# A change to a kernel

A Trainium2 kernel in raw Bass. Each change is traced through the code before it is run; then its result is given, and at the end why.

## The inputs

From the reference program:

~~~python
kernel_name = 'mk_early_fusion_d1_tok_img768_r4_c99640'
~~~

The reference program's inputs, by name, type and shape:

~~~text
x: float32 [16, 3, 96, 96]
txt: float32 [16, 77, 192]
L0_tok_proj_w: float32 [192, 768]
L0_tok_proj_b: float32 [192]
L0_tok_cls_token: float32 [1, 1, 192]
L0_tok_pos_embedding: float32 [1, 37, 192]
L0_attn_qkv_w: float32 [576, 192]
L0_attn_qkv_b: float32 [576]
L0_attn_proj_w: float32 [192, 192]
L0_attn_proj_b: float32 [192]
L0_attn_gate_w: float32 [8, 192]
L0_attn_lora_a: float32 [8, 192, 8]
L0_attn_lora_b: float32 [8, 8, 576]
L0_ffn_input_ids: int32 [1, 512]
L0_ffn_gate_w: float32 [192, 8]
L0_ffn_gate_bias: float32 [8]
L0_ffn_w1: float32 [8, 192, 768]
L0_ffn_w2: float32 [8, 768, 192]
L0_ffn_w3: float32 [8, 192, 768]
L0_ffn_w1s: float32 [192, 768]
L0_ffn_w2s: float32 [768, 192]
L0_ffn_w3s: float32 [192, 768]
~~~

## The kernel

This version passes the check below. Parts that the changes do not touch are left out, as marked.

~~~python
from contextlib import ExitStack
import concourse.bass as bass
from concourse import mybir
F32 = mybir.dt.float32
U32 = mybir.dt.uint32
I32 = mybir.dt.int32
ALU = mybir.AluOpType
ACT = mybir.ActivationFunctionType
AX = mybir.AxisListType
B, NPATCH, NTXT, D = 16, 36, 77, 192
NEMB = NPATCH + 1
N = NEMB + NTXT
T = B * N
KP = 768
H, HD, NG, NJ = 12, 16, 3, 4
E, R, I = 8, 8, 768
DC = D // 2
LIMIT = 10.0
SILU_LIMIT = 9.999546021312976
EPS = 1e-5
SCALE = HD ** -0.5
QG = NG * 128
QOFF, KOFF, VOFF, LOFF = 0, QG, 2 * QG, 2 * QG + D
NLG = E * R + E
NWA = LOFF + NLG
VW = HD + 1
P = 128
PP = D - P
MOST = -(-T // P)
TILES = (2 * T + E * (P - 1)) // P
SPARE = TILES + 1 - -(-2 * T // P)
LOADS = TILES + 1
ROW = D + 2
ID, WT = D, D + 1
HALF = I // 2
KH = HALF // P
LATE = 4
ET = -(-B * NPATCH // P)
GB = 2
GE = GB * E
FILL = -(-(GB * N + P) // P)
REGION = -(-(T - GB * N + FILL * P) // P) * P
C_ID, C_TRI, C_ONE, C_IOTA = 0, P, P + N, 2 * P + N
C_J = C_IOTA + GE
C_T = C_J + E * MOST
C_TT = C_T + LOADS * E
C_POW = C_TT + LOADS
C_TOK = C_POW + 3
C_FILL = C_TOK + B
C_REG = C_FILL + 1
C_BIAS = C_REG + E
C_ALL = C_BIAS + GE
def load_expert(queue, w1, w2, w3, w13, wdn, done, e):
    for src, at in ((w1, 0), (w3, I)):
        queue.dma_start(w13[0:DC, bass.ds(e + 1, 1), :].rearrange("p a (c m) -> p (a c) m", c=2)[:, :, at:at + I],
                        src[bass.ds(e, 1)].rearrange("a (c p) i -> p (a c) i", c=2)).then_inc(done, 16)
    queue.dma_start(wdn[:, bass.ds(e + 1, 1), :].rearrange("p a (k d) -> p (a k) d", d=D),
                    w2[bass.ds(e, 1)].rearrange("a (k p) d -> p (a k) d", p=P)).then_inc(done, 16)
def program(nc, patches, txt, proj_w, pos_rows, small, wa, bqk, bv, out_w, gate_w, consts, w1, w2, w3, w1s, w2s, w3s,
            acc, xs, emb):
    with ExitStack() as ctx:
        def sb(name, shape, dt=F32):
            return ctx.enter_context(nc.sbuf_tensor(name, shape, dt))
        def sem(name):
            return ctx.enter_context(nc.semaphore(name))
# ... lines 66 to 70 left out
        def lend(k, rows_, size):
            part = (late13, late2)[k][0:rows_, used[k]:used[k] + size]
            used[k] += size
            assert used[k] <= LATE * (4 * I, (I // P) * D)[k]
            return part
# ... lines 76 to 79 left out
        patch_sb = lend(0, P, 6 * B * NPATCH).rearrange("p (k m) -> p k m", k=6)
        wa_sb = lend(1, P, 2 * NWA).rearrange("p (c n) -> p c n", c=2)
        pw_sb = lend(1, P, 6 * D).rearrange("p (k d) -> p k d", k=6)
        pr_sb = lend(1, P, ET * D).rearrange("p (k d) -> p k d", k=ET)
# ... lines 84 to 95 left out
        h2 = [sb(f"h2{s}", [N, D]) for s in range(2)]
# ... lines 97 to 104 left out
        rt = sb("rt", [N, 18, GE])
# ... lines 106 to 124 left out
        emb_sb = lend(0, P, ET * D).rearrange("p (k d) -> p k d", k=ET)
        last_rows = [[xh[0], xh[1]], [xin[0][0:N, :], xin[1][0:N, :]]]
        clsrow = small_sb[:, D:2 * D]
        ps = ctx.enter_context(nc.psum_tensor("ps", [P, 8, 512], F32))
        ident = cst[:, C_ID:C_ID + P]
        LG, U, Z, Z2, Q, SP, SC, A, AM, M1, M2, PICK, RANK, TMP, W0, W1, W2, W3 = range(18)
        def bank(b):
            return ps[:, b, :]
        const_in, wa_in, w_shared, w_in = (sem(x) for x in ("const_in", "wa_in", "w_shared", "w_in"))
        h_in = [sem(f"h_in{s}") for s in range(2)]
        emb_ps, emb_done, emb_out, cls_done, ones_done = (sem(x) for x in ("emb_ps", "emb_done", "emb_out", "cls_done", "ones_done"))
        xT_ps, lora_ps, hgT_ps, q_ps, k_ps, v_ps = (sem(x) for x in ("xT_ps", "lora_ps", "hgT_ps", "q_ps", "k_ps", "v_ps"))
        s_ps, pT_ps, pv_ps, oT_ps, proj_ps = (sem(x) for x in ("s_ps", "pT_ps", "pv_ps", "oT_ps", "proj_ps"))
        x2T_ps, logit_ps = sem("x2T_ps"), sem("logit_ps")
        bn1, mv1, veps, rstd1, xn_done, xT_done = (sem(x) for x in ("bn1", "mv1", "veps", "rstd1", "xn_done", "xT_done"))
        gmax, gexp, grcp, hg_done, hgT_done = (sem(x) for x in ("gmax", "gexp", "grcp", "hg_done", "hgT_done"))
        q_done, k_done, v_done = sem("q_done"), sem("k_done"), sem("v_done")
        smax, ssub, p_done, pT_done = (sem(x) for x in ("smax", "ssub", "p_done", "pT_done"))
        ssum, o_done, oT_done, h2_done = sem("ssum"), sem("o_done"), sem("oT_done"), sem("h2_done")
        bn2, mv2, rstd2, x2_done, x2T_done, row_done = (sem(x) for x in ("bn2", "mv2", "rstd2", "x2_done", "x2T_done", "row_done"))
        sum_done = sem("sum_done")
        acc_out = [sem(f"acc_out{s}") for s in range(2)]
# ... lines 147 to 150 left out
        copied, weighted, scat1, scat2 = sem("copied"), sem("weighted"), sem("scat1"), sem("scat2")
        tables, fill_done, fill_out, spare_out = sem("tables"), sem("fill_done"), sem("fill_out"), sem("spare_out")
# ... lines 153 to 158 left out
        @block.sync
        def _(sp):
            def load_h(n, s):
                sp.dma_start(h[s][0:1, :], clsrow).then_inc(h_in[s], 16)
                sp.dma_start(h[s][1:NEMB, :], emb[bass.ds(n * NPATCH, NPATCH), :]).then_inc(h_in[s], 16)
                sp.dma_start(h[s][NEMB:N, :], txt[bass.ds(n, 1)].rearrange("a t d -> (a t) d")).then_inc(h_in[s], 16)
            sp.dma_start(cst[:, :], consts[:, :]).then_inc(const_in, 16)
            sp.dma_start(small_sb[:, :], small[:, :]).then_inc(const_in, 16)
            sp.dma_start(pw_sb, proj_w[:, :, :]).then_inc(const_in, 16)
            sp.dma_start(patch_sb, patches[:, :, :]).then_inc(const_in, 16)
            sp.dma_start(pr_sb, pos_rows[:, :, :]).then_inc(const_in, 16)
            for dst, src in ((wa_sb, wa), (gw_sb[:, :, :], gate_w), (ow_sb[:, :, :], out_w)):
                sp.dma_start(dst, src[:, :, :]).then_inc(wa_in, 16)
            sp.dma_start(bqk_sb[:, :], bqk[:, :]).then_inc(wa_in, 16)
            sp.dma_start(bv_sb[:, :], bv[:, :]).then_inc(wa_in, 16)
            sp.wait_ge(emb_done, ET)
            full = B * NPATCH // P
            sp.dma_start(emb[0:full * P, :].rearrange("(k p) d -> p k d", p=P), emb_sb[:, 0:full, :]).then_inc(emb_out, 16)
            sp.dma_start(emb[full * P:, :], emb_sb[0:B * NPATCH - full * P, full, :]).then_inc(emb_out, 16)
            sp.wait_ge(cls_done, 1)
            sp.wait_ge(emb_out, 32)
            load_h(0, 0)
            load_h(1, 1)
            sp.wait_ge(fill_done, 3)
            sp.dma_start(xs[E * REGION:, :].rearrange("(t p) c -> p t c", p=P),
                         filler[:, :].unsqueeze(1).broadcast_to([P, SPARE, ROW])).then_inc(spare_out, 16)
            sp.dma_start(acc[T:T + P, :], filler[:, 0:D]).then_inc(spare_out, 16)
            def store_sum(n, s):
                sp.wait_ge(sum_done, n + 1)
                sp.dma_start(acc[bass.ds(n * N, N), :], h2[s][:, :]).then_inc(acc_out[s], 16)
            def step(n, s, before, more):
                if before:
                    store_sum(n - 1, 1 - s)
                if more:
                    sp.wait_ge(h2_done, n + 1)
                    load_h(n + 2, s)
# ... lines 195 to 202 left out
            for e in range(E):
                first = sp.value_load(ftab[0:1, e:e + 1], min_val=e * REGION, max_val=e * REGION + T - GB * N)
                sp.dma_start(xs[bass.ds(first, FILL * P), :].rearrange("(t p) c -> p t c", p=P),
                             filler[:, :].unsqueeze(1).broadcast_to([P, FILL, ROW])).then_inc(fill_out, 16)
            sp.wait_ge(proj_ps, B)
            sp.wait_ge(emb_out, 32)
            sp.wait_ge(w_in, 48 * (E - LATE))
            with sp.Fori(E - LATE, E) as e:
                load_expert(sp, w1, w2, w3, w13, wdn, w_in, e)
            store_sum(B - 1, 1)
            def load_tile(t, s):
                row = sp.value_load(rtab[0:1, bass.ds(t, 1)], min_val=0, max_val=E * REGION + (SPARE - 1) * P)
                weights_in = sp.value_load(wtab[0:1, bass.ds(t, 1)], min_val=48 * (E - LATE), max_val=48 * E)
                sp.wait_ge(w_in, weights_in)
                sp.nop(nofuse=True)
                if not (isinstance(t, int) and t < 2):
                    sp.wait_ge(rxT_ps, t - 1)
                    sp.wait_ge(meta_done, t - 1)
                sp.nop(nofuse=True)
                sp.dma_start(xin[s][:, :], xs[bass.ds(row, P), :]).then_inc(x_in[s], 16)
            sp.wait_ge(tables, 1)
            sp.wait_ge(spare_out, 32)
            sp.wait_ge(fill_out, 16 * E)
            sp.wait_ge(scat1, 16 * B)
            sp.wait_ge(scat2, 16 * B)
            sp.wait_ge(w_in, 48 * (E - LATE))
            load_tile(0, 0)
            load_tile(1, 1)
            with sp.Fori(1, LOADS // 2) as i:
                load_tile(2 * i, 0)
                load_tile(2 * i + 1, 1)
            load_tile(LOADS - 1, 0)
            sp.wait_ge(acc_out[0], 8 * B)
            sp.wait_ge(acc_out[1], 8 * B)
            sp.wait_ge(x_in[0], 8 * (LOADS + 1))
            sp.wait_ge(x_in[1], 8 * (LOADS - 1))
            sp.wait_ge(y_out, 16 * TILES)
        @block.tensor
        def _(pe):
            mm = nc.tensor.matmul
            pe.wait_ge(const_in, 80)
            for t in range(ET):
                w = min(P, B * NPATCH - t * P)
                for k in range(6):
                    mm(bank(t)[0:w, 0:D], patch_sb[:, k, t * P:t * P + w], pw_sb[:, k, :], start=(k == 0), stop=False)
                mm(bank(t)[0:w, 0:D], cst[0:1, C_ONE:C_ONE + w], small_sb[:, 0:D], start=False, stop=True)\
                    .then_inc(emb_ps, 1)
            def transpose_x(n, s):
                pe.wait_ge(xn_done, n + 1)
                nc.tensor.transpose(bank(2)[:, 0:N], xh[s][:, 0:P], ident[0:N, 0:N])
                nc.tensor.transpose(bank(2)[0:PP, N:2 * N], xh[s][:, P:D], ident[0:N, 0:N]).then_inc(xT_ps, 1)
            def lora_down(n, s):
                pe.wait_ge(xT_done, 2 * n + 2)
                out = bank(2)[0:N, 2 * N:2 * N + NLG]
                mm(out, xT1[s][:, 0, :], wa_sb[:, 0, LOFF:NWA], start=True, stop=False)
                mm(out, xT1[s][0:PP, 1, :], wa_sb[0:PP, 1, LOFF:NWA], start=False, stop=True).then_inc(lora_ps, 1)
            def transpose_hg(n, s):
                pe.wait_ge(hg_done, n + 1)
                nc.tensor.transpose(bank(2)[:, 0:N], xh[s][:, P:2 * P], ident[0:N, 0:N]).then_inc(hgT_ps, 1)
# ... lines 262 to 275 left out
            def scores(n, s):
                pe.wait_ge(q_done, n + 1)
                pe.wait_ge(k_done, n + 1)
                for half in range(2):
                    if half == 1:
                        pe.wait_ge(v_done, n + 1)
                    for g in range(NG):
                        for j in (2 * half, 2 * half + 1):
                            at = slice(32 * j, 32 * j + HD)
                            last = mm(bank(j)[0:N, g * N:(g + 1) * N], qT[s][at, g * N:(g + 1) * N],
                                      kT[s][at, g * N:(g + 1) * N], start=True, stop=True)
                    last.then_inc(s_ps, 1)
            def transpose_p(n, s, half):
                pe.wait_ge(p_done, 2 * n + half + 1)
                for a in range(6 * half, 6 * half + 6):
                    last = nc.tensor.transpose(bank(a // 3)[0:N, (a % 3) * N:(a % 3 + 1) * N],
                                               prob[s][:, a * N:(a + 1) * N], ident[0:N, 0:N])
                last.then_inc(pT_ps, 1)
# ... lines 294 to 309 left out
            def transpose_o(n, s):
                pe.wait_ge(o_done, n + 1)
                for c in range(2):
                    last = nc.tensor.transpose(bank(1)[0:DC, c * N:(c + 1) * N], o[s][:, c * DC:(c + 1) * DC],
                                               ident[0:N, 0:N])
                last.then_inc(oT_ps, 1)
            def project(n, s):
                pe.wait_ge(oT_done, n + 1)
                out = bank(3)[0:N, 0:D]
                mm(out, oT[s][0:DC, 0, :], ow_sb[0:DC, 0, :], start=True, stop=False)
                mm(out, oT[s][0:DC + 1, 1, :], ow_sb[0:DC + 1, 1, :], start=False, stop=True).then_inc(proj_ps, 1)
            def transpose_x2(n, s):
                pe.wait_ge(x2_done, n + 1)
                for c in range(2):
                    last = nc.tensor.transpose(bank(6)[0:DC, c * N:(c + 1) * N], x2[s][:, c * DC:(c + 1) * DC],
                                               ident[0:N, 0:N])
                last.then_inc(x2T_ps, 1)
            def route(n, s):
                pe.wait_ge(x2T_done, n + 1)
                for c in range(2):
                    last = mm(bank(6)[0:N, 2 * N:2 * N + E], x2T[s][:, c, :], gw_sb[:, c, :], start=(c == 0), stop=(c == 1))
                last.then_inc(logit_ps, 1)
            def rank(g, b):
                pe.wait_ge(picks, g + 1)
                mm(bank(b)[0:N, 0:GE], cst[0:N, C_TRI:C_TRI + N], rt[:, PICK, :], start=True, stop=True)
                mm(bank(b)[0:N, GE:2 * GE], cst[0:N, C_ONE:C_ONE + N], rt[:, PICK, :], start=True, stop=True)\
                    .then_inc(rank_ps, 1)
            def shared_in(n, s, half, up):
                for c in range(2):
                    at = c * 2 * I + up * I + half * HALF
                    last = mm(bank(4 + up)[0:N, 0:HALF], x2T[s][:, c, :], w13[0:DC, 0, at:at + HALF],
                              start=(c == 0), stop=(c == 1))
                last.then_inc((g_ps, u_ps)[up], 1)
            def shared_turn(n, half):
                pe.wait_ge(hh_done, 2 * n + half + 1)
                if half == 0:
                    pe.wait_ge(logit_done, n + 1)
                for k in range(KH):
                    last = nc.tensor.transpose(bank(6)[:, k * N:(k + 1) * N], hbuf[half][0:N, k * P:(k + 1) * P],
                                               ident[0:N, 0:N])
                last.then_inc(hT_ps, 1)
            def shared_down(n, half):
                pe.wait_ge(hT_done, 2 * n + half + 1)
                if half == 0 and not (isinstance(n, int) and n == 0):
                    pe.wait_ge(sum_done, n)
                for k in range(KH):
                    kk = half * KH + k
                    last = mm(bank(7)[0:N, 0:D], hT[half][:, k, 0:N], wdn[:, 0, kk * D:(kk + 1) * D],
                              start=(kk == 0), stop=(kk == I // P - 1))
                if half == 1:
                    last.then_inc(y_ps, 1)
            def step(n, s, before, after, ranks, ranked):
# ... lines 362 to 398 left out
                if ranks is not None:
                    rank(ranks, 5)
            pe.wait_ge(wa_in, 80)
            pe.wait_ge(ones_done, 6)
            pe.wait_ge(emb_done, ET)
            transpose_x(0, 0)
            lora_down(0, 0)
            transpose_hg(0, 0)
            qkv(0, 0)
            step(0, 0, False, True, None, None)
            pe.wait_ge(w_shared, 48)
            step(1, 1, True, True, None, None)
            step(2, 0, True, True, None, None)
# ... lines 412 to 431 left out
            def x_transpose(t, s, times):
                pe.wait_ge(x_in[s], times)
                for c in range(2):
                    last = nc.tensor.transpose(ps[0:DC, 7, c * P:(c + 1) * P], xin[s][:, c * DC:(c + 1) * DC], ident)
                last.then_inc(rxT_ps, 1)
            def gate_up(e, s, half, up):
                for c in range(2):
                    at = c * 2 * I + up * I + half * HALF
                    last = mm(ps[:, 2 * up + half, 0:HALF], xT[s][:, c, :], w13[0:DC, e, at:at + HALF],
                              start=(c == 0), stop=(c == 1))
                last.then_inc((rg_ps, ru_ps)[up], 1)
            def h_transpose(t, half):
                pe.wait_ge(rhh_done, 2 * t + half + 1)
                for k in range(KH):
                    last = nc.tensor.transpose(ps[:, 4 + half, k * P:(k + 1) * P], hbuf[half][:, k * P:(k + 1) * P], ident)
                last.then_inc(rhT_ps, 1)
            def down(t, e, half):
                pe.wait_ge(rhT_done, 2 * t + half + 1)
                if half == 0 and not (isinstance(t, int) and t == 0):
                    pe.wait_ge(y_done, t)
                for k in range(KH):
                    kk = half * KH + k
                    last = mm(ps[:, 6, 0:D], hT[half][:, k, :], wdn[:, e, kk * D:(kk + 1) * D],
                              start=(kk == 0), stop=(kk == I // P - 1))
                if half == 1:
                    last.then_inc(ry_ps, 1)
            def tile(t, s, e, e_before, times):
                pe.wait_ge(rxT_done, t + 1)
                gate_up(e, s, 0, 0)
                h_transpose(t - 1, 1)
                gate_up(e, s, 0, 1)
                down(t - 1, e_before, 1)
                x_transpose(t + 1, 1 - s, times)
                gate_up(e, s, 1, 0)
                h_transpose(t, 0)
                gate_up(e, s, 1, 1)
                down(t, e, 0)
            def experts(t, n):
                _, e = nc.values_load_multi_w_load_instructions(
                    etab[0:1, bass.ds(t, n)], engines=(mybir.EngineType.PE,), min_val=0, max_val=E,
                    skip_runtime_bounds_check_because="the router writes 1 to E")
                return e
            x_transpose(0, 0, 16)
            e0, = experts(0, 1)
            pe.wait_ge(rxT_done, 1)
            gate_up(e0, 0, 0, 0)
            gate_up(e0, 0, 0, 1)
            x_transpose(1, 1, 16)
            gate_up(e0, 0, 1, 0)
# ... lines 481 to 492 left out
        def _(act):
            cp = nc.scalar.copy
            act.wait_ge(const_in, 80)
            act.wait_ge(wa_in, 80)
            for src, at in ((w1s, 0), (w3s, I)):
                act.dma_start(w13[0:DC, 0, :].rearrange("p (c m) -> p c m", c=2)[:, :, at:at + I],
                              src.rearrange("(c p) i -> p c i", c=2)).then_inc(w_shared, 16)
            act.dma_start(wdn[:, 0, :].rearrange("p (k d) -> p k d", d=D),
                          w2s.rearrange("(k p) d -> p k d", p=P)).then_inc(w_shared, 16)
            def x_copies(n, s):
                act.wait_ge(xT_ps, n + 1)
                cp(xT1[s][:, 0, :], bank(2)[:, 0:N]).then_inc(xT_done, 1)
                cp(xT1[s][0:PP, 1, :], bank(2)[0:PP, N:2 * N]).then_inc(xT_done, 1)
            def gate_exp(n, s):
                act.wait_ge(gmax, n + 1)
                nc.scalar.activation(st[s][:, 20:20 + E], bank(2)[0:N, 2 * N + E * R:2 * N + NLG], ACT.Exp,
                                     bias=st[s][:, 16:17], accum_out=st[s][:, 17:18]).then_inc(gexp, 1)
            def hg_copy(n, s):
                act.wait_ge(hgT_ps, n + 1)
                cp(xT1[s][:, 1, :], bank(2)[:, 0:N]).then_inc(hgT_done, 1)
            def p_exp(n, s, half):
                act.wait_ge(ssub, 2 * n + half + 1)
                part = prob[s][:, half * 6 * N:(half + 1) * 6 * N]
                nc.scalar.activation(part, part, ACT.Exp, scale=SCALE).then_inc(p_done, 1)
            def pT_copy(n, s, half):
                act.wait_ge(pT_ps, 2 * n + half + 1)
                cp(probT[s][:, half * 6 * N:(half + 1) * 6 * N].rearrange("p (b m) -> p b m", b=2),
                   ps[0:N, 2 * half:2 * half + 2, 0:3 * N]).then_inc(pT_done, 1)
            def oT_copy(n, s):
                act.wait_ge(oT_ps, n + 1)
                cp(oT[s][0:DC, :, :].rearrange("p c n -> p (c n)"), bank(1)[0:DC, 0:2 * N]).then_inc(oT_done, 1)
            def x2T_copy(n, s):
                act.wait_ge(x2T_ps, n + 1)
                cp(x2T[s][:, :, :].rearrange("p c n -> p (c n)"), bank(6)[0:DC, 0:2 * N]).then_inc(x2T_done, 1)
            def shared_tanh(n, half):
                act.wait_ge(g_ps, 2 * n + half + 1)
                nc.scalar.activation(gbuf[half][0:N, :], bank(4)[0:N, 0:HALF], ACT.Tanh, scale=0.5).then_inc(act_done, 1)
            def shared_turned(n, half):
                act.wait_ge(hT_ps, 2 * n + half + 1)
                nc.scalar.activation(hT[half][:, :, 0:N], bank(6)[:, 0:KH * N].rearrange("p (k n) -> p k n", k=KH),
                                     ACT.Copy, scale=0.5).then_inc(hT_done, 1)
            def group_exp(g):
                act.wait_ge(absl, g + 1)
                nc.scalar.activation(rt[:, U, :], rt[:, TMP, :], ACT.Exp, scale=-1.0).then_inc(uexp, 1)
            def step(n, s, before, after, group):
# ... lines 538 to 577 left out
            shared_tanh(B - 1, 0)
            act.wait_ge(row_done, B)
            for k in range(GB):
                for c in range(2):
                    cp(last_rows[k][c][:, 0:WT], rows[:, B - GB + k, 0:WT]).then_inc(staged, 1)
            shared_tanh(B - 1, 1)
            shared_turned(B - 1, 0)
            shared_turned(B - 1, 1)
            nc.scalar.activation(st[0][0:1, 30:31], cst[0:1, 0:1], ACT.Silu)
            def silu(t, half):
                act.wait_ge(rg_ps, 2 * t + half + 1)
                nc.scalar.activation(gbuf[half][:, :], ps[:, half, 0:HALF], ACT.Silu).then_inc(silu_done, 1)
            def hT_copy(t, half):
                act.wait_ge(rhT_ps, 2 * t + half + 1)
                cp(hT[half][:, :, :].rearrange("p k n -> p (k n)"), ps[:, 4 + half, 0:HALF]).then_inc(rhT_done, 1)
            def xT_copy(t, s):
                act.wait_ge(rxT_ps, t + 1)
                cp(xT[s][:, :, :].rearrange("p c n -> p (c n)"), ps[0:DC, 7, 0:2 * P]).then_inc(rxT_done, 1)
            def tile(t, s):
                silu(t, 0)
                hT_copy(t - 1, 1)
                xT_copy(t + 1, 1 - s)
                silu(t, 1)
                hT_copy(t, 0)
# ... lines 602 to 612 left out
        def _(pool):
            pool.wait_ge(const_in, 80)
            def rstd_of(n, s, mv, at, done, count):
                pool.wait_ge(mv, n + 1)
                pool.tensor_tensor(st[s][:, at:at + 1], st[s][:, at - 1:at], cst[0:N, C_POW + 2:C_POW + 3],
                                   ALU.add).then_inc(veps, 1)
                pool.wait_ge(veps, count)
                pool.tensor_tensor(st[s][:, at + 1:at + 2], st[s][:, at:at + 1], cst[0:N, C_POW:C_POW + 1],
                                   ALU.pow).then_inc(done, 1)
# ... lines 622 to 636 left out
            def square_root(g):
                pool.wait_ge(softp, g + 1)
                pool.tensor_tensor(rt[:, SC, :], rt[:, SP, :], cst[0:N, C_POW + 1:C_POW + 2].broadcast_to([N, GE]),
                                   ALU.pow).then_inc(root, 1)
            def step(n, s, after, out, group):
                if after:
                    rstd_of(n + 1, 1 - s, mv1, 8, rstd1, 2 * n + 2)
                if out is not None:
                    scatter(out, s)
                rstd_of(n, s, mv2, 12, rstd2, 2 * n + 3 if after else 2 * n + 2)
                pool.wait_ge(x2_done, n + 1)
                pool.nop(nofuse=True)
                pool.tensor_copy(rows[:, bass.ds(n, 1), 0:D], x2[s][:, :].unsqueeze(1)).then_inc(row_done, 1)
                if group is not None:
                    square_root(group)
# ... lines 652 to 666 left out
            scatter(g - 1, 1)
            pool.wait_ge(fill_out, 16 * E)
            pool.wait_ge(slots, g + 1)
            pool.wait_ge(weights, g + 1)
# ... lines 671 to 678 left out
            def add_rows(t, s):
                pool.wait_ge(meta_done, t + 1)
                pool.nop(nofuse=True)
                pool.tensor_copy(idx[s][:, :], meta[:, bass.ds(t, 1), 0]).then_inc(idx_done, 1)
                pool.wait_ge(idx_done, t + 1)
                pool.wait_ge(y_done, t + 1)
                if not (isinstance(t, int) and t == 0):
                    pool.wait_ge(y_out, 16 * t)
                pool.nop(nofuse=True)
                pool.indirect_dma_start(acc[:, :], bass.IndirectOffsetOnAxis(idx[s][:, 0:1], 0),
                                        yout[s][:, :], None, compute_op=ALU.add).then_inc(y_out, 16)
            pool.wait_ge(spare_out, 32)
            pool.wait_ge(acc_out[0], 8 * B)
            pool.wait_ge(acc_out[1], 8 * B)
            add_rows(0, 0)
            with pool.Fori(0, (TILES - 1) // 2) as i:
# ... lines 695 to 698 left out
        def _(dve):
            V = nc.vector
            V.memset(filler[:, 0:D], 0.0).then_inc(fill_done, 1)
            V.memset(filler[:, WT:WT + 1], 0.0).then_inc(fill_done, 1)
            for s in range(2):
                V.memset(oT[s][DC:DC + 1, 1, :], 1.0).then_inc(ones_done, 1)
                V.memset(va[s][:, :, HD:VW], 1.0).then_inc(ones_done, 1)
            dve.wait_ge(const_in, 80)
            V.tensor_copy(filler[:, ID:ID + 1], cst[:, C_FILL:C_FILL + 1]).then_inc(fill_done, 1)
            V.tensor_copy(rows[:, :, ID], cst[0:N, C_TOK:C_TOK + B]).then_inc(ones_done, 1)
            V.tensor_copy(run[:, :], cst[0:N, C_REG:C_REG + E]).then_inc(ones_done, 1)
            V.tensor_tensor(clsrow, clsrow, small_sb[:, 2 * D:3 * D], ALU.add).then_inc(cls_done, 1)
            for t in range(ET):
                w = min(P, B * NPATCH - t * P)
                dve.wait_ge(emb_ps, t + 1)
                V.tensor_tensor(emb_sb[0:w, t, :], bank(t)[0:w, 0:D], pr_sb[0:w, t, :], ALU.add).then_inc(emb_done, 1)
            def norm1(n, s, times):
                dve.wait_ge(h_in[s], times)
                V.bn_stats(st[s][:, 0:6], h[s][:, :]).then_inc(bn1, 1)
                dve.wait_ge(bn1, n + 1)
                dve.nop(nofuse=True)
                V.bn_aggr(st[s][:, 6:8], st[s][:, 0:6]).then_inc(mv1, 1)
            def norm1_end(n, s):
                dve.wait_ge(rstd1, n + 1)
                V.tensor_scalar(xh[s][:, 0:D], h[s][:, :], st[s][:, 6:7], st[s][:, 9:10], ALU.subtract, ALU.mult)\
                    .then_inc(xn_done, 1)
            def gate_max(n, s):
                dve.wait_ge(lora_ps, n + 1)
                V.tensor_reduce(st[s][:, 16:17], bank(2)[0:N, 2 * N + E * R:2 * N + NLG], AX.X, ALU.max, negate=True)\
                    .then_inc(gmax, 1)
            def gated(n, s):
                dve.wait_ge(gexp, n + 1)
                V.reciprocal(st[s][:, 18:19], st[s][:, 17:18]).then_inc(grcp, 1)
                dve.wait_ge(grcp, n + 1)
                V.scalar_tensor_tensor(xh[s][:, D:2 * P].rearrange("p (e r) -> p e r", r=R),
                                       bank(2)[0:N, 2 * N:2 * N + E * R].rearrange("p (e r) -> p e r", r=R), st[s][:, 18:19],
                                       st[s][:, 20:20 + E].unsqueeze(2).broadcast_to([N, E, R]),
                                       ALU.mult, ALU.mult).then_inc(hg_done, 1)
            def qk_bias(n, s, b):
                dst, done_ps, done = ((qT, q_ps, q_done), (kT, k_ps, k_done))[b - 1]
                dve.wait_ge(done_ps, n + 1)
                V.tensor_tensor(dst[s].rearrange("p (g m) -> p g m", g=NG),
                                bank(b)[:, 0:NG * N].rearrange("p (g m) -> p g m", g=NG),
                                bqk_sb[:, (b - 1) * NG:b * NG].unsqueeze(2).broadcast_to([P, NG, N]),
                                ALU.add).then_inc(done, 1)
            def v_bias(n, s):
                dve.wait_ge(v_ps, n + 1)
                V.tensor_tensor(va[s][:, :, 0:HD], bank(3)[0:N, 0:D].rearrange("p (h d) -> p h d", d=HD),
                                bv_sb[:, :].rearrange("p (h d) -> p h d", d=HD), ALU.add).then_inc(v_done, 1)
            def softmax(n, s, half):
                dve.wait_ge(s_ps, 2 * n + half + 1)
                sv = ps[0:N, 2 * half:2 * half + 2, 0:NG * N].rearrange("p j (g k) -> p j g k", g=NG)
                mx = smx[s][:, 6 * half:6 * half + 6].rearrange("p (j g) -> p j g", j=2)
                V.tensor_reduce(mx, sv, AX.X, ALU.max).then_inc(smax, 1)
                dve.wait_ge(smax, 2 * n + half + 1)
                V.tensor_tensor(prob[s][:, half * 6 * N:(half + 1) * 6 * N].rearrange("p (j g k) -> p j g k", j=2, g=NG),
                                sv, mx.unsqueeze(3).broadcast_to([N, 2, NG, N]), ALU.subtract).then_inc(ssub, 1)
            def attend_end(n, s):
                dve.wait_ge(pv_ps, n + 1)
                ov = bank(0)[0:N, 0:H * VW].rearrange("p (h d) -> p h d", d=VW)
                V.reciprocal(smx[s][:, H:2 * H], ov[:, :, HD]).then_inc(ssum, 1)
                dve.wait_ge(ssum, n + 1)
                V.tensor_tensor(o[s][:, :].rearrange("p (h d) -> p h d", d=HD), ov[:, :, 0:HD],
                                smx[s][:, H:2 * H].unsqueeze(2).broadcast_to([N, H, HD]), ALU.mult).then_inc(o_done, 1)
            def residual(n, s, times):
                if times is not None:
                    dve.wait_ge(acc_out[s], times)
                dve.wait_ge(proj_ps, n + 1)
                V.tensor_tensor(h2[s][:, :], bank(3)[0:N, 0:D], h[s][:, :], ALU.add).then_inc(h2_done, 1)
                dve.wait_ge(h2_done, n + 1)
                V.bn_stats(st[s][:, 0:6], h2[s][:, :]).then_inc(bn2, 1)
                dve.wait_ge(bn2, n + 1)
                dve.nop(nofuse=True)
                V.bn_aggr(st[s][:, 10:12], st[s][:, 0:6]).then_inc(mv2, 1)
            def norm2(n, s):
                dve.wait_ge(rstd2, n + 1)
                V.tensor_scalar(x2[s][:, :], h2[s][:, :], st[s][:, 10:11], st[s][:, 13:14], ALU.subtract, ALU.mult)\
                    .then_inc(x2_done, 1)
            def logit_copy(n, s):
                dve.wait_ge(logit_ps, n + 1)
                V.tensor_copy(rt[:, LG, s * E:(s + 1) * E], bank(6)[0:N, 2 * N:2 * N + E]).then_inc(logit_done, 1)
            def shared_gate(n, half):
                dve.wait_ge(act_done, 2 * n + half + 1)
                V.scalar_tensor_tensor(gbuf[half][0:N, :], gbuf[half][0:N, :], 1.0, bank(4)[0:N, 0:HALF],
                                       ALU.add, ALU.mult).then_inc(gs_done, 1)
            def shared_hidden(n, half):
                dve.wait_ge(u_ps, 2 * n + half + 1)
                V.tensor_scalar(ubuf[half][0:N, :], bank(5)[0:N, 0:HALF], -LIMIT, LIMIT, ALU.max, ALU.min)\
                    .then_inc(clip_done, 1)
                dve.wait_ge(gs_done, 2 * n + half + 1)
                dve.wait_ge(clip_done, 2 * n + half + 1)
                V.scalar_tensor_tensor(hbuf[half][0:N, :], gbuf[half][0:N, :], 2 * SILU_LIMIT, ubuf[half][0:N, :],
                                       ALU.min, ALU.mult).then_inc(hh_done, 1)
            def shared_sum(n, s):
                dve.wait_ge(y_ps, n + 1)
                dve.wait_ge(x2_done, n + 1)
                V.tensor_tensor(h2[s][:, :], bank(7)[0:N, 0:D], h2[s][:, :], ALU.add).then_inc(sum_done, 1)
            steps = [0]
            def link(g, ins):
                steps[0] += 1
                ins.then_inc(rstep, 1)
                dve.wait_ge(rstep, RSTEPS * g + steps[0])
            def rv(k):
                return rt[:, k, :].rearrange("p (n e) -> p n e", e=E)
            def over_e(a):
                return a.unsqueeze(2).broadcast_to([N, GB, E])
            iota = cst[0:N, C_IOTA:C_IOTA + GE]
            def absolute(g):
                V.scalar_tensor_tensor(rt[:, TMP, :], rt[:, LG, :], -1.0, rt[:, LG, :], ALU.mult, ALU.max).then_inc(absl, 1)
            def softplus_a(g):
                steps[0] = 0
                dve.wait_ge(uexp, g + 1)
                link(g, V.tensor_scalar(rt[:, Z, :], rt[:, U, :], 2.0, None, ALU.add))
                link(g, V.reciprocal(rt[:, Z, :], rt[:, Z, :]))
                link(g, V.tensor_tensor(rt[:, Z, :], rt[:, Z, :], rt[:, U, :], ALU.mult))
                link(g, V.tensor_tensor(rt[:, Z2, :], rt[:, Z, :], rt[:, Z, :], ALU.mult))
                link(g, V.tensor_scalar(rt[:, Q, :], rt[:, Z2, :], 1.0 / 17, 1.0 / 15, ALU.mult, ALU.add))
                link(g, V.tensor_tensor(rt[:, Q, :], rt[:, Q, :], rt[:, Z2, :], ALU.mult))
                for c in (13, 11, 9):
                    link(g, V.scalar_tensor_tensor(rt[:, Q, :], rt[:, Q, :], 1.0 / c, rt[:, Z2, :], ALU.add, ALU.mult))
            def softplus_b(g):
                for c in (7, 5, 3):
                    link(g, V.scalar_tensor_tensor(rt[:, Q, :], rt[:, Q, :], 1.0 / c, rt[:, Z2, :], ALU.add, ALU.mult))
                link(g, V.scalar_tensor_tensor(rt[:, Q, :], rt[:, Q, :], 1.0, rt[:, Z, :], ALU.add, ALU.mult))
                link(g, V.tensor_scalar(rt[:, Z, :], rt[:, LG, :], 0.0, None, ALU.max))
                V.scalar_tensor_tensor(rt[:, SP, :], rt[:, Q, :], 2.0, rt[:, Z, :], ALU.mult, ALU.add).then_inc(softp, 1)
            def choose(g, mask, col):
                link(g, V.tensor_reduce(rs[:, col, :], rv(A), AX.X, ALU.max))
                link(g, V.tensor_tensor(rv(mask), rv(A), over_e(rs[:, col, :]), ALU.is_ge))
                link(g, V.tensor_tensor(rt[:, mask, :], rt[:, mask, :], iota, ALU.mult))
                link(g, V.tensor_reduce(rs[:, col, :], rv(mask), AX.X, ALU.min))
                link(g, V.tensor_tensor(rv(mask), iota.rearrange("p (n e) -> p n e", e=E), over_e(rs[:, col, :]), ALU.is_equal))
            def first_choice(g):
                dve.wait_ge(root, g + 1)
                link(g, V.tensor_tensor(rt[:, A, :], rt[:, SC, :], cst[0:N, C_BIAS:C_BIAS + GE], ALU.add))
                choose(g, M1, 0)
                link(g, V.scalar_tensor_tensor(rt[:, A, :], rt[:, M1, :], -3.0e38, rt[:, A, :], ALU.mult, ALU.add))
            def second_choice(g):
                choose(g, M2, 1)
                V.tensor_tensor(rt[:, PICK, :], rt[:, M1, :], rt[:, M2, :], ALU.add).then_inc(picks, 1)
            def shares(g):
                if not (isinstance(g, int) and g == 0):
                    dve.wait_ge(weighted, 4 * g)
                link(g, V.tensor_tensor(rt[:, W0, :], rt[:, M1, :], rt[:, SC, :], ALU.mult))
                link(g, V.tensor_tensor(rt[:, W1, :], rt[:, M2, :], rt[:, SC, :], ALU.mult))
                link(g, V.tensor_reduce(rs[:, 2:4, :], rt[:, W0:W0 + 2, :].rearrange("p a (n e) -> p a n e", e=E), AX.X, ALU.add))
                link(g, V.tensor_tensor(rs[:, 4, :], rs[:, 2, :], rs[:, 3, :], ALU.add))
                link(g, V.tensor_scalar(rs[:, 4, :], rs[:, 4, :], 1e-6, None, ALU.max))
                link(g, V.reciprocal(rs[:, 4, :], rs[:, 4, :]))
                V.tensor_tensor(rs[:, 2:4, :], rs[:, 2:4, :], rs[:, 4, :].unsqueeze(1).broadcast_to([N, 2, GB]), ALU.mult)\
                    .then_inc(weights, 1)
            def rank_copy(g, b):
                dve.wait_ge(rank_ps, g + 1)
                V.tensor_copy(rt[:, W2:W2 + 2, :].rearrange("p a b -> p (a b)"), bank(b)[0:N, 0:2 * GE]).then_inc(rank_copied, 1)
            def place_rows(g, slot1=slots_of[0][0], slot2=slots_of[0][1], reused=True):
                dve.wait_ge(rank_copied, g + 1)
                if reused and not (isinstance(g, int) and g == 0):
                    dve.wait_ge(scat2, 32 * g)
                    dve.wait_ge(scat1, 32 * g)
                for k in range(GB):
                    part = slice(k * E, (k + 1) * E)
                    link(g, V.tensor_tensor(rt[:, RANK, part], rt[:, W2, part], run[:, :], ALU.add))
                    link(g, V.tensor_tensor(run[:, :], run[:, :], rt[:, W3, part], ALU.add))
                link(g, V.tensor_tensor(rt[:, W0, :], rt[:, M1, :], rt[:, RANK, :], ALU.mult))
                link(g, V.tensor_tensor(rt[:, W1, :], rt[:, M2, :], rt[:, RANK, :], ALU.mult))
                link(g, V.tensor_reduce(rs[:, 6:8, :], rt[:, W0:W0 + 2, :].rearrange("p a (n e) -> p a n e", e=E), AX.X, ALU.add))
                V.tensor_copy(slot1[:, :], rs[:, 6, :])
                V.tensor_copy(slot2[:, :], rs[:, 7, :]).then_inc(slots, 1)
            def step(n, s, before, after, times, stored, place, soft, pick):
# ... lines 868 to 872 left out
                if before:
                    logit_copy(n - 1, z)
                    if soft is not None:
                        dve.wait_ge(logit_done, n)
                        absolute(soft)
                    shared_gate(n - 1, 0)
                if after:
                    norm1(n + 1, z, times)
                if before:
                    shared_hidden(n - 1, 0)
                if after:
                    norm1_end(n + 1, z)
                if place is not None:
                    steps[0] = PLACED
                    shares(place)
                    place_rows(place)
                if soft is not None:
                    softplus_a(soft)
                if pick is not None:
                    steps[0] = SOFT
                    first_choice(pick)
                if before:
# ... lines 895 to 908 left out
                norm2(n, s)
                if after:
                    qk_bias(n + 1, z, 2)
                    v_bias(n + 1, z)
                if before:
                    shared_sum(n - 1, z)
            norm1(0, 0, 48)
            norm1_end(0, 0)
            gate_max(0, 0)
            gated(0, 0)
            qk_bias(0, 0, 1)
            qk_bias(0, 0, 2)
            v_bias(0, 0)
# ... lines 922 to 937 left out
            V.tensor_copy(ftab[:, :], run[0:1, :]).then_inc(fill_from, 1)
            logit_copy(B - 1, 1)
            dve.wait_ge(logit_done, B)
            absolute(last)
            softplus_a(last)
            softplus_b(last)
            shared_gate(B - 1, 0)
            shared_hidden(B - 1, 0)
            first_choice(last)
            second_choice(last)
            rank_copy(last, 0)
            place_rows(last, *slots_of[1], reused=False)
            shares(last)
            assert steps[0] == RSTEPS
            ends = [0]
            def then(ins):
                ends[0] += 1
                ins.then_inc(rstep, 1)
                dve.wait_ge(rstep, RSTEPS * (B // 2) + ends[0])
# ... lines 957 to 982 left out
            def hidden(t, half):
                dve.wait_ge(ru_ps, 2 * t + half + 1)
                V.tensor_scalar(ubuf[half][:, :], ps[:, 2 + half, 0:HALF], -LIMIT, LIMIT, ALU.max, ALU.min)\
                    .then_inc(rclip_done, 1)
                dve.wait_ge(rclip_done, 2 * t + half + 1)
                dve.wait_ge(silu_done, 2 * t + half + 1)
                V.scalar_tensor_tensor(hbuf[half][:, :], gbuf[half][:, :], SILU_LIMIT, ubuf[half][:, :],
                                       ALU.min, ALU.mult).then_inc(rhh_done, 1)
            def meta_copy(t, s, times):
                dve.wait_ge(x_in[s], times)
                V.tensor_copy(meta[:, bass.ds(t, 1), :], xin[s][:, ID:ROW].unsqueeze(1)).then_inc(meta_done, 1)
            def result(t, s):
                dve.wait_ge(ry_ps, t + 1)
                if not (isinstance(t, int) and t < 2):
                    dve.wait_ge(y_out, 16 * t - 16)
                V.tensor_scalar(yout[s][:, :], ps[:, 6, 0:D], meta[:, bass.ds(t, 1), 1], None, ALU.mult)\
                    .then_inc(y_done, 1)
# ... lines 1000 to 1003 left out
            def tile(t, s, times):
                hidden(t, 0)
                meta_copy(t + 1, 1 - s, times)
                result(t - 1, 1 - s)
                hidden(t, 1)
# ... lines 1009 to 1015 left out
SOFT = 14
PLACED = SOFT + 7 + 5
RSTEPS = PLACED + 6 + 7
def kernel(**inputs):
# ... lines 1020 to 1026 left out
    patches = x.transpose(1, 0, 2)
    proj_w = a["L0_tok_proj_w"].T.reshape(6, P, D).transpose(1, 0, 2)
# ... lines 1029 to 1031 left out
    def heads_apart(m):
        out = np.zeros((m.shape[0], LOFF), f32)
        for part in range(2):
            to = out[:, part * QG:(part + 1) * QG].reshape(-1, NG, NJ, 32)
            to[:, :, :, 0:HD] = m[:, part * D:(part + 1) * D].reshape(-1, NG, NJ, HD)
        out[:, VOFF:] = m[:, 2 * D:]
        return out
# ... lines 1039 to 1057 left out
    consts[:, C_IOTA:C_IOTA + GE] = np.tile(np.arange(E) - E, GB)
    consts[:, C_J:C_J + E * MOST] = np.tile(P * np.arange(MOST), E)
# ... lines 1060 to 1065 left out
    consts[:, C_BIAS:C_BIAS + GE] = np.tile(a["L0_ffn_gate_bias"], GB)
# ... lines 1067 to 1073 left out
    args = [nc.dram_tensor(k, v.shape, _mybir.dt.from_np(v.dtype), kind="ExternalInput").ap() for k, v in arrays.items()]
    args.append(nc.dram_tensor("acc", (T + P, D), F32, kind="ExternalOutput").ap())
    args.append(nc.dram_tensor("xs", (E * REGION + SPARE * P, ROW), F32, kind="Internal").ap())
    args.append(nc.dram_tensor("emb", (B * NPATCH, D), F32, kind="Internal").ap())
# ... lines 1078 to 1081 left out
~~~

## The check

Each version is built for the chip and then run in the instruction-level simulator with its race detector on. The run must end, and the outputs must be finite and agree with the reference within bounds. A version can fail by a data race, a semaphore race, a deadlock, NaN or inf, wrong values, a read of memory that it has not written, or a refusal by the build. The simulator fills memory that was never written with NaN and refuses most reads of bytes that still belong to an earlier tile.

## Change 1, to the kernel above

~~~diff
--- before.py
+++ after.py
@@ -130,9 +130,10 @@
         LG, U, Z, Z2, Q, SP, SC, A, AM, M1, M2, PICK, RANK, TMP, W0, W1, W2, W3 = range(18)
         def bank(b):
             return ps[:, b, :]
-        const_in, wa_in, w_shared, w_in = (sem(x) for x in ("const_in", "wa_in", "w_shared", "w_in"))
+        const_in, patch_in, wa_in, w_shared, w_in = (sem(x) for x in ("const_in", "patch_in", "wa_in", "w_shared", "w_in"))
         h_in = [sem(f"h_in{s}") for s in range(2)]
-        emb_ps, emb_done, emb_out, cls_done, ones_done = (sem(x) for x in ("emb_ps", "emb_done", "emb_out", "cls_done", "ones_done"))
+        emb_ps, emb_done, first_emb_out, emb_out = (sem(x) for x in ("emb_ps", "emb_done", "first_emb_out", "emb_out"))
+        cls_done, ones_done = sem("cls_done"), sem("ones_done")
         xT_ps, lora_ps, hgT_ps, q_ps, k_ps, v_ps = (sem(x) for x in ("xT_ps", "lora_ps", "hgT_ps", "q_ps", "k_ps", "v_ps"))
         s_ps, pT_ps, pv_ps, oT_ps, proj_ps = (sem(x) for x in ("s_ps", "pT_ps", "pv_ps", "oT_ps", "proj_ps"))
         x2T_ps, logit_ps = sem("x2T_ps"), sem("logit_ps")
@@ -162,27 +163,32 @@
                 sp.dma_start(h[s][0:1, :], clsrow).then_inc(h_in[s], 16)
                 sp.dma_start(h[s][1:NEMB, :], emb[bass.ds(n * NPATCH, NPATCH), :]).then_inc(h_in[s], 16)
                 sp.dma_start(h[s][NEMB:N, :], txt[bass.ds(n, 1)].rearrange("a t d -> (a t) d")).then_inc(h_in[s], 16)
+            sp.dma_start(pw_sb, proj_w[:, :, :]).then_inc(const_in, 16)
+            sp.dma_start(patch_sb[:, :, 0:P], patches[:, :, 0:P]).then_inc(const_in, 16)
             sp.dma_start(cst[:, :], consts[:, :]).then_inc(const_in, 16)
             sp.dma_start(small_sb[:, :], small[:, :]).then_inc(const_in, 16)
-            sp.dma_start(pw_sb, proj_w[:, :, :]).then_inc(const_in, 16)
-            sp.dma_start(patch_sb, patches[:, :, :]).then_inc(const_in, 16)
             sp.dma_start(pr_sb, pos_rows[:, :, :]).then_inc(const_in, 16)
+            sp.dma_start(patch_sb[:, :, P:], patches[:, :, P:]).then_inc(patch_in, 16)
             for dst, src in ((wa_sb, wa), (gw_sb[:, :, :], gate_w), (ow_sb[:, :, :], out_w)):
                 sp.dma_start(dst, src[:, :, :]).then_inc(wa_in, 16)
             sp.dma_start(bqk_sb[:, :], bqk[:, :]).then_inc(wa_in, 16)
             sp.dma_start(bv_sb[:, :], bv[:, :]).then_inc(wa_in, 16)
+            sp.wait_ge(emb_done, 1)
+            sp.dma_start(emb[0:P, :], emb_sb[:, 0, :]).then_inc(first_emb_out, 16)
+            sp.wait_ge(cls_done, 1)
+            sp.wait_ge(first_emb_out, 16)
+            assert 2 * NPATCH <= P
+            load_h(0, 0)
+            load_h(1, 1)
             sp.wait_ge(emb_done, ET)
             full = B * NPATCH // P
-            sp.dma_start(emb[0:full * P, :].rearrange("(k p) d -> p k d", p=P), emb_sb[:, 0:full, :]).then_inc(emb_out, 16)
+            sp.dma_start(emb[P:full * P, :].rearrange("(k p) d -> p k d", p=P), emb_sb[:, 1:full, :]).then_inc(emb_out, 16)
             sp.dma_start(emb[full * P:, :], emb_sb[0:B * NPATCH - full * P, full, :]).then_inc(emb_out, 16)
-            sp.wait_ge(cls_done, 1)
-            sp.wait_ge(emb_out, 32)
-            load_h(0, 0)
-            load_h(1, 1)
             sp.wait_ge(fill_done, 3)
             sp.dma_start(xs[E * REGION:, :].rearrange("(t p) c -> p t c", p=P),
                          filler[:, :].unsqueeze(1).broadcast_to([P, SPARE, ROW])).then_inc(spare_out, 16)
             sp.dma_start(acc[T:T + P, :], filler[:, 0:D]).then_inc(spare_out, 16)
+            sp.wait_ge(emb_out, 32)
             def store_sum(n, s):
                 sp.wait_ge(sum_done, n + 1)
                 sp.dma_start(acc[bass.ds(n * N, N), :], h2[s][:, :]).then_inc(acc_out[s], 16)
@@ -209,10 +215,15 @@
             sp.wait_ge(w_in, 48 * (E - LATE))
             with sp.Fori(E - LATE, E) as e:
                 load_expert(sp, w1, w2, w3, w13, wdn, w_in, e)
-            store_sum(B - 1, 1)
             def load_tile(t, s):
                 row = sp.value_load(rtab[0:1, bass.ds(t, 1)], min_val=0, max_val=E * REGION + (SPARE - 1) * P)
                 weights_in = sp.value_load(wtab[0:1, bass.ds(t, 1)], min_val=48 * (E - LATE), max_val=48 * E)
+                if isinstance(t, int) and t == 0:
+                    sp.wait_ge(spare_out, 32)
+                    sp.wait_ge(fill_out, 16 * E)
+                    sp.wait_ge(scat1, 16 * B)
+                    sp.wait_ge(scat2, 16 * B)
+                    sp.wait_ge(w_in, 48 * (E - LATE))
                 sp.wait_ge(w_in, weights_in)
                 sp.nop(nofuse=True)
                 if not (isinstance(t, int) and t < 2):
@@ -221,11 +232,6 @@
                 sp.nop(nofuse=True)
                 sp.dma_start(xin[s][:, :], xs[bass.ds(row, P), :]).then_inc(x_in[s], 16)
             sp.wait_ge(tables, 1)
-            sp.wait_ge(spare_out, 32)
-            sp.wait_ge(fill_out, 16 * E)
-            sp.wait_ge(scat1, 16 * B)
-            sp.wait_ge(scat2, 16 * B)
-            sp.wait_ge(w_in, 48 * (E - LATE))
             load_tile(0, 0)
             load_tile(1, 1)
             with sp.Fori(1, LOADS // 2) as i:
@@ -243,6 +249,8 @@
             pe.wait_ge(const_in, 80)
             for t in range(ET):
                 w = min(P, B * NPATCH - t * P)
+                if t == 1:
+                    pe.wait_ge(patch_in, 16)
                 for k in range(6):
                     mm(bank(t)[0:w, 0:D], patch_sb[:, k, t * P:t * P + w], pw_sb[:, k, :], start=(k == 0), stop=False)
                 mm(bank(t)[0:w, 0:D], cst[0:1, C_ONE:C_ONE + w], small_sb[:, 0:D], start=False, stop=True)\
@@ -471,6 +479,7 @@
                     etab[0:1, bass.ds(t, n)], engines=(mybir.EngineType.PE,), min_val=0, max_val=E,
                     skip_runtime_bounds_check_because="the router writes 1 to E")
                 return e
+            pe.wait_ge(sum_done, B)
             x_transpose(0, 0, 16)
             e0, = experts(0, 1)
             pe.wait_ge(rxT_done, 1)
@@ -584,6 +593,8 @@
             shared_turned(B - 1, 0)
             shared_turned(B - 1, 1)
             nc.scalar.activation(st[0][0:1, 30:31], cst[0:1, 0:1], ACT.Silu)
+            act.wait_ge(sum_done, B)
+            act.dma_start(acc[(B - 1) * N:T, :], h2[1][:, :]).then_inc(acc_out[1], 16)
             def silu(t, half):
                 act.wait_ge(rg_ps, 2 * t + half + 1)
                 nc.scalar.activation(gbuf[half][:, :], ps[:, half, 0:HALF], ACT.Silu).then_inc(silu_done, 1)
@@ -708,10 +719,6 @@
             V.tensor_copy(rows[:, :, ID], cst[0:N, C_TOK:C_TOK + B]).then_inc(ones_done, 1)
             V.tensor_copy(run[:, :], cst[0:N, C_REG:C_REG + E]).then_inc(ones_done, 1)
             V.tensor_tensor(clsrow, clsrow, small_sb[:, 2 * D:3 * D], ALU.add).then_inc(cls_done, 1)
-            for t in range(ET):
-                w = min(P, B * NPATCH - t * P)
-                dve.wait_ge(emb_ps, t + 1)
-                V.tensor_tensor(emb_sb[0:w, t, :], bank(t)[0:w, 0:D], pr_sb[0:w, t, :], ALU.add).then_inc(emb_done, 1)
             def norm1(n, s, times):
                 dve.wait_ge(h_in[s], times)
                 V.bn_stats(st[s][:, 0:6], h[s][:, :]).then_inc(bn1, 1)
@@ -811,14 +818,16 @@
                 link(g, V.tensor_scalar(rt[:, Z, :], rt[:, U, :], 2.0, None, ALU.add))
                 link(g, V.reciprocal(rt[:, Z, :], rt[:, Z, :]))
                 link(g, V.tensor_tensor(rt[:, Z, :], rt[:, Z, :], rt[:, U, :], ALU.mult))
+            def series(g, odds):
+                for c in odds:
+                    link(g, V.scalar_tensor_tensor(rt[:, Q, :], rt[:, Q, :], 1.0 / c, rt[:, Z2, :], ALU.add, ALU.mult))
+            def softplus_b(g):
                 link(g, V.tensor_tensor(rt[:, Z2, :], rt[:, Z, :], rt[:, Z, :], ALU.mult))
                 link(g, V.tensor_scalar(rt[:, Q, :], rt[:, Z2, :], 1.0 / 17, 1.0 / 15, ALU.mult, ALU.add))
                 link(g, V.tensor_tensor(rt[:, Q, :], rt[:, Q, :], rt[:, Z2, :], ALU.mult))
-                for c in (13, 11, 9):
-                    link(g, V.scalar_tensor_tensor(rt[:, Q, :], rt[:, Q, :], 1.0 / c, rt[:, Z2, :], ALU.add, ALU.mult))
-            def softplus_b(g):
-                for c in (7, 5, 3):
-                    link(g, V.scalar_tensor_tensor(rt[:, Q, :], rt[:, Q, :], 1.0 / c, rt[:, Z2, :], ALU.add, ALU.mult))
+                series(g, (13, 11, 9))
+            def softplus_c(g):
+                series(g, (7, 5, 3))
                 link(g, V.scalar_tensor_tensor(rt[:, Q, :], rt[:, Q, :], 1.0, rt[:, Z, :], ALU.add, ALU.mult))
                 link(g, V.tensor_scalar(rt[:, Z, :], rt[:, LG, :], 0.0, None, ALU.max))
                 V.scalar_tensor_tensor(rt[:, SP, :], rt[:, Q, :], 2.0, rt[:, Z, :], ALU.mult, ALU.add).then_inc(softp, 1)
@@ -878,13 +887,14 @@
                     shared_gate(n - 1, 0)
                 if after:
                     norm1(n + 1, z, times)
-                if before:
-                    shared_hidden(n - 1, 0)
-                if after:
-                    norm1_end(n + 1, z)
                 if place is not None:
                     steps[0] = PLACED
                     shares(place)
+                if before:
+                    shared_hidden(n - 1, 0)
+                if after:
+                    norm1_end(n + 1, z)
+                if place is not None:
                     place_rows(place)
                 if soft is not None:
                     softplus_a(soft)
@@ -912,7 +922,14 @@
                     v_bias(n + 1, z)
                 if before:
                     shared_sum(n - 1, z)
-            norm1(0, 0, 48)
+                if soft is not None:
+                    softplus_c(soft)
+            for t in range(ET):
+                if t == ET - 1:
+                    norm1(0, 0, 48)
+                w = min(P, B * NPATCH - t * P)
+                dve.wait_ge(emb_ps, t + 1)
+                V.tensor_tensor(emb_sb[0:w, t, :], bank(t)[0:w, 0:D], pr_sb[0:w, t, :], ALU.add).then_inc(emb_done, 1)
             norm1_end(0, 0)
             gate_max(0, 0)
             gated(0, 0)
@@ -941,6 +958,7 @@
             absolute(last)
             softplus_a(last)
             softplus_b(last)
+            softplus_c(last)
             shared_gate(B - 1, 0)
             shared_hidden(B - 1, 0)
             first_choice(last)
~~~

### Trace

1. Hunks in order.
   - Semaphores: `patch_in` and `first_emb_out` are new; `cls_done, ones_done` are re-declared.
   - SP start: loads are reordered, `patch_sb` is split at column P, `emb` is split at row P, `load_h(0, 0)` and `load_h(1, 1)` move up, and `wait_ge(emb_out, 32)` moves below the spare stores.
   - SP end: `store_sum(B - 1, 1)` is removed and five waits move inside `load_tile(0, 0)`.
   - PE: gains `patch_in` at t == 1 and `sum_done` B before the first `x_transpose` (bank 7).
   - ACT: gains a wait on `sum_done` B and the last `acc` store from `h2[1]`.
   - DVE: the embedding loop moves after the definitions with `norm1(0, 0, 48)` inside; softplus becomes a, b, c; `shares(place)` moves before `shared_hidden`; `softplus_c(soft)` ends the step; the tail calls it too.

2. Input counts. `const_in` now receives pw, first patch part, cst, small and pr: 5 × 16 = 80, and every printed consumer waits for the full 80. The rest of the patches (columns 128 to 575) post `patch_in` 16. PE at t = 0 reads `patch_sb[:, k, 0:128]`, covered by 80; t = 1 first touches column 128 and follows `pe.wait_ge(patch_in, 16)`. Every byte read is covered by a full completion count.

3. Embedding round trip. ET = ceil(576/128) = 5, full = 4. Rows 0 to 127 go out after `emb_done` ≥ 1; rows 128 to 511 from `emb_sb[:, 1:4, :]` and rows 512 to 575 from `emb_sb[0:64, 4, :]` after 5. Could `load_h(0)` or `load_h(1)` read unwritten rows? They read rows 0 to 35 and 36 to 71, inside 128, after `wait_ge(first_emb_out, 16)`. The Trainium skill's DMA page says two DMAs on one queue are not ordered and that the full 16 means the data landed; that wait is present. `load_h(2)` reads rows 72 to 107 only inside `step`, after the relocated `wait_ge(emb_out, 32)`. Later reuse of the lent `emb_sb` by `load_expert` on SP follows both output semaphores on the same queue.

4. Does `norm1(0, 0, 48)` inside the loop close a cycle? DVE does t = 0 to 3, giving `emb_done` 4, then waits `h_in[0]` ≥ 48. SP needs `emb_done` 1, `cls_done` 1 (incremented by DVE earlier) and `first_emb_out` 16, then issues three loads. None needs t = 4. DVE then reads bank 4, gives `emb_done` 5, and PE's `wait_ge(emb_done, ET)` passes. `norm1_end` needs Pool's `rstd1`, whose input `mv1` is already posted. `norm1` is now defined before its use.

5. Softplus counter. Old: a had 9 links, b had 5, so SOFT = 14. New: a has 3, b has 3 + 3 = 6, c has 3 + 2 = 5; the sum is 14. The count is right if b still runs in the same step between a and c; the call of `softplus_b` is in the left-out lines, and its old place had to follow a with the counter at 9 and precede the next step's SOFT. The tail calls a, b, c, then `first_choice`, so `assert steps[0] == RSTEPS`, 14 + 7 + 5 + 7 + 6 = 39, holds.

6. Can the later `softp` starve Pool or be overrun? Pool's `square_root(g)` comes last in its step, after `row_done`. DVE reaches `softplus_c` after `norm2`, `qk_bias`, `v_bias` and `shared_sum(n - 1)`; the Pool work printed as needed for these, `rstd1` and `rstd2`, precedes `square_root`. `first_choice` of the next step waits `root`. LG is read in c by a linked instruction, so the next `logit_copy` is behind a completed read. Z and Q between b and c are touched only by the softplus code among printed functions. No cycle follows from these lines.

7. `shares(place)` earlier. `logit_copy(n - 1)` completes a group at n = 2g + 2, so soft(g) is there, pick(g) at 2g + 3 and place(g) at 2g + 4. At n = 6, place is 1: `shares(1)` waits `weighted` ≥ 4, the previous group's weighting. Could that weighting need this step's `norm1_end` or `shared_hidden`? `scatter` and much of `step` are left out. The printed Pool step runs `scatter(out, s)` after `rstd_of(n + 1, ...)`, whose `mv1` comes from `norm1`, still ahead of `shares`. The tail `scatter(g - 1, 1)` fits group 0 finishing by step 5. On the printed lines the wait is met; a weighting that needs later work of the same step would be a threat, and none is shown.

8. Link values: PLACED = 26, six links in `shares` reach 32, seven in `place_rows` reach 39. The interposed `shared_hidden` and `norm1_end` use their own semaphores, so `steps[0]` passes through untouched. W0, W1 and the weights in `rs` are not touched by either.

9. SP without `sum_done` B. What did that wait protect? First, PSUM: bank 7 holds the last shared sum read by `shared_sum(B - 1)`. `x_transpose(0)` writes bank 7, now after `pe.wait_ge(sum_done, B)`, B = 16. The PSUM page's warning about two engines in one bank is met by that wait. Second, `xin`: loads may now start before the last sum, but `xin` doubles as `last_rows`, whose scatters are awaited by `scat1` and `scat2` ≥ 256 before the first load. `xs` stays guarded by `fill_out` 128 and `spare_out` 32, all in `load_tile(0, 0)` before its DMA; `load_tile(1, 1)` follows on SP. The two `value_load`s stay after `wait_ge(tables, 1)`.

10. The ACT store. `sum_done` 16 needs `y_ps` 16, which needs `hT_done` from `shared_turned(B - 1, 1)`, issued earlier on ACT: no cycle. The DMA reads `h2[1]` after its completed write and covers rows 1695 to 1807. Does `acc_out[1]` mix increments? SP stores n = 1, 3, ..., 13, reaching 112; `residual` before sum 15 waits for slot 1's earlier store (its `times` argument is left out). ACT then takes it to 128, exactly what Pool and SP await as 8 × 16 before accumulating or ending. Both waiters need the full total, so no partial sum satisfies them.

11. Routed buffers: ACT's `gbuf` write now follows its own `sum_done` wait, and PE's gate matmuls follow PE's, so the last shared reads of `gbuf`, `hbuf` and banks 4 to 7 are behind both.

12. Weighing up: no certain fault was found. The riskiest new access is the first `x_transpose` into bank 7 while the last shared sum may be unread, closed by `pe.wait_ge(sum_done, B)`. Remaining doubt is a deadlock through `shares` waiting on `weighted` in unseen lines. The forecast is a pass.

Verdict before the run: it passes the check (chance of passing: 87 in 100).

### Result

The version passed the check.

## Why change 1 passed

A near version failed with a data race:

~~~text
PsumBankConflict: PSUM bank conflict (core 0): PE WRITE(ps) and the earlier DVE READ(ps) both use PSUM bank 7, partitions 0-31, and nothing orders them: the earlier instruction is DVE instruction #838 and engine PE is only synchronized with DVE instructions through #837.
Prior Instruction I-4081 : DVE TensorTensor wait:S[x2_done]>=16 out=[dt.float32@h21_set:[[192, 114], [1, 192]]] in=[dt.float32@ps_set+3584:[[4096, 114], [1, 192]], dt.float32@h21_set:[[192, 114], [1, 192]]] op=AluOpType.add  update:S[sum_done]++1
[cut]
~~~

From that version to this one:

~~~diff
--- before.py
+++ after.py
@@ -480,4 +480,5 @@
                     skip_runtime_bounds_check_because="the router writes 1 to E")
                 return e
+            pe.wait_ge(sum_done, B)
             x_transpose(0, 0, 16)
             e0, = experts(0, 1)
@@ -719,8 +720,4 @@
             V.tensor_copy(run[:, :], cst[0:N, C_REG:C_REG + E]).then_inc(ones_done, 1)
             V.tensor_tensor(clsrow, clsrow, small_sb[:, 2 * D:3 * D], ALU.add).then_inc(cls_done, 1)
-            for t in range(ET):
-                w = min(P, B * NPATCH - t * P)
-                dve.wait_ge(emb_ps, t + 1)
-                V.tensor_tensor(emb_sb[0:w, t, :], bank(t)[0:w, 0:D], pr_sb[0:w, t, :], ALU.add).then_inc(emb_done, 1)
             def norm1(n, s, times):
                 dve.wait_ge(h_in[s], times)
@@ -928,5 +925,10 @@
                 if soft is not None:
                     softplus_c(soft)
-            norm1(0, 0, 48)
+            for t in range(ET):
+                if t == ET - 1:
+                    norm1(0, 0, 48)
+                w = min(P, B * NPATCH - t * P)
+                dve.wait_ge(emb_ps, t + 1)
+                V.tensor_tensor(emb_sb[0:w, t, :], bank(t)[0:w, 0:D], pr_sb[0:w, t, :], ALU.add).then_inc(emb_done, 1)
             norm1_end(0, 0)
             gate_max(0, 0)
~~~

The easiest place to break was PSUM bank 7. `shared_sum(B - 1)` reads `bank(7)[0:N, 0:D]` on DVE, and the first `x_transpose` writes `ps[0:DC, 7, ...]` on PE.

In the earlier kernel SP ran `store_sum(B - 1, 1)`, with its `sp.wait_ge(sum_done, n + 1)`, before `load_tile(0, 0)`. PE waits for that load through `x_in[0]`, so the order reached PE indirectly. The change moves the last store to the ACT queue. SP can then load `xin` before the last sum, and `x_in` no longer orders PE behind it. `pe.wait_ge(sum_done, B)` restores the order directly: B is 16, and the sixteenth `sum_done` increment comes from that last sum.

The near version lacks this line. Its message names the pair's DVE side: a TensorTensor add waiting `x2_done` >= 16, reading ps at element 3584 = 7 × 512 and updating `sum_done`. PE was synchronized only through #837, one short of #838. The PE write is likely the first `x_transpose`. The two embedding-loop hunks touch neither side of this pair.

The rule comes from the message and the PSUM page: two engines on one bank and quadrant must be ordered. The chip behaviour was not run.

The trace in hindsight. The forecast was right. Step 9 decided it: it found what the removed SP wait had protected, the bank 7 hand-over, and closed it with `pe.wait_ge(sum_done, B)`.

Step 10 is false where it says the ACT store "covers rows 1695 to 1807". N = 36 + 1 + 77 = 114, so `(B - 1) * N` is 1710 and T is 1824: rows 1710 to 1823. Its `acc_out[1]` count, 112 + 16 = 128, is right.

Steps 5, 6 and 7 lean on left-out lines: the place of `softplus_b`, the step's remaining order, the group schedule and where `weighted` is incremented. The pass settles for this run the doubt in steps 7 and 12 about a deadlock through `shares`.

To carry over. When a store and its wait move to another queue, list every later access that the wait ordered indirectly, here a PE write to a PSUM bank reached through a load's semaphore, and check that each such access is still ordered, by its engine's own wait or indirectly.
